# A change to a kernel

A Trainium2 kernel in raw Bass. Each change is traced through the code before it is run; then its result is given, and at the end why.

## The inputs

From the reference program:

~~~python
kernel_name = 'mk_xattn_ffn_d2_seqx_r8_2a8dde'
~~~

The reference program's inputs, by name, type and shape:

~~~text
x: float32 [2, 512, 128]
ctx_1024: float32 [2, 154, 128]
mask_BxS2_bk0: bool [2, 154]
L0_xattn_Wq: float32 [128, 128]
L0_xattn_bq: float32 [128]
L0_xattn_Wk: float32 [128, 128]
L0_xattn_bk: float32 [128]
L0_xattn_Wv: float32 [128, 128]
L0_xattn_bv: float32 [128]
L0_xattn_Wo: float32 [128, 128]
L0_xattn_bo: float32 [128]
L0_xattn_gamma: float32 [128]
L0_xattn_beta: float32 [128]
L0_ffn_wf: float32 [128, 128]
L0_ffn_uf: float32 [128, 128]
L0_ffn_bf: float32 [128]
L0_ffn_wi: float32 [128, 128]
L0_ffn_ui: float32 [128, 128]
L0_ffn_bi: float32 [128]
L0_ffn_wc: float32 [128, 128]
L0_ffn_uc: float32 [128, 128]
L0_ffn_bc: float32 [128]
L0_ffn_wo: float32 [128, 128]
L0_ffn_uo: float32 [128, 128]
L0_ffn_bo: float32 [128]
L0_ffn_in_c: float32 [128]
L1_xattn_Wq: float32 [128, 128]
L1_xattn_bq: float32 [128]
L1_xattn_Wkv: float32 [128, 256]
L1_xattn_bkv: float32 [256]
L1_xattn_Wo: float32 [128, 128]
L1_xattn_bo: float32 [128]
L1_ffn_Wg: float32 [128, 8]
L1_ffn_bg: float32 [8]
L1_ffn_W1: float32 [8, 128, 256]
L1_ffn_b1: float32 [8, 256]
L1_ffn_W2: float32 [8, 256, 128]
L1_ffn_b2: float32 [8, 128]
~~~

## The kernel

This version passes the check below. Parts that the changes do not touch are left out, as marked.

~~~python
from contextlib import ExitStack
import concourse.bass as bass
from concourse import mybir
P = 128
NB = 2
NJ = 4
T = NJ * P
TK = 154
KB = 32
TKP = P + KB
KR = TK - P
H = 16
HD = P // H
# ... lines 14 to 32 stand in the diff
U8 = mybir.dt.uint8
U32 = mybir.dt.uint32
ALU = mybir.AluOpType
ACT = mybir.ActivationFunctionType
AX = mybir.AxisListType
W_FFN = ("wf", "wi", "wc", "uf", "ui", "uc", "wo", "uo")
C_BQ0, C_BF, C_BI, C_BC, C_INC, C_BOF, C_BK1, C_BQ1, C_B1 = 0, 1, 2, 3, 4, 5, 6, 7, 8
N_COLS = C_B1 + E * HC
# ... lines 41 to 58 left out
def two_blocks(nc, x, ctxt, mask, w_ctx, w_l0, w_ffn, w_l1, cols, rows, w1, w2, b2, out):
    with ExitStack() as ctx:
        def sb(name, shape, dt=F32):
            return ctx.enter_context(nc.sbuf_tensor(name, shape, dt))
        bank = [ctx.enter_context(nc.psum_tensor(f"bank{i}", [P, 512], F32)) for i in range(8)]
        def sem(name):
            return ctx.enter_context(nc.semaphore(name))
        x_t = sb("x_t", [P, NB, NJ, P])
# ... lines 67 to 73 stand in the diff
        w3_s = sb("w3_s", [P, 2 * P + E])
        col = sb("col", [P, N_COLS])
# ... lines 76 to 84 left out
        b2_part = sb("b2_part", [3 * E, 3, P], BF16)
# ... lines 86 to 92 stand in the diff
        iota_f = sb("iota_f", [P, E])
# ... lines 94 to 107 left out
        k0 = sb("k0", [P, NB, 2, P])
# ... lines 109 to 126 left out
        NPR = 2 * (HG + 1)
        prob = sb("prob", [P, NPR, T])
        g_act = prob[:, 0:NB * 3].rearrange("p (b g) t -> p b g t", b=NB)
# ... lines 130 to 137 left out
        s_n = a_n
# ... lines 139 to 159 stand in the diff
        o_f = z_f
# ... lines 161 to 188 left out
        ld_ctx = sem("ld_ctx")
        ld_row = sem("ld_row")
        ld_col = sem("ld_col")
# ... lines 192 to 195 left out
        ld_w3 = sem("ld_w3")
# ... lines 197 to 199 left out
        consts_ready = sem("consts_ready")
# ... lines 201 to 203 left out
        r_ready = sem("r_ready")
# ... lines 205 to 211 stand in the diff
        pad_ready = sem("pad_ready")
# ... lines 213 to 216 left out
        rstd_ready = sem("rstd_ready")
# ... lines 218 to 224 stand in the diff
        v0_ready = sem("v0_ready")
        v1_ready = sem("v1_ready")
        kv0_mm = sem("kv0_mm")
# ... lines 228 to 235 stand in the diff
        a_f_ready = sem("a_f_ready")
# ... lines 237 to 257 left out
        s_ready = sem("s_ready")
# ... lines 259 to 273 stand in the diff
        o_ev_ready = sem("o_ev_ready")
# ... lines 275 to 309 left out
        UPB = H + HQ
        UNITS = [(hq, i) for hq in range(HQ) for i in range(HG + 1)]
        UNITS_ALL = NB * UPB
# ... lines 313 to 338 stand in the diff
            return n != NB * E - 1 and (c == 0 or n % 2 == 0 or n < E)
        def lo_counts(n):
            at = [lo_on_pool(v // HC, v % HC) for v in range(n)]
            return sum(at), n - sum(at)
        block = ctx.enter_context(nc.Block())
        @block.sync
        def _(sp):
            for b in range(NB):
                sp.dma_start(x_t[:, b], x[b].rearrange("(p j) d -> p j d", j=NJ)).then_inc(ld_x[b], 16)
            sp.dma_start(row[:], rows.partition_broadcast(P)).then_inc(ld_row, 16)
            sp.dma_start(w0_s[:], w_l0).then_inc(ld_w0, 16)
            sp.dma_start(wf_s[:], w_ffn).then_inc(ld_wf, 16)
            sp.dma_start(w3_s[:], w_l1).then_inc(ld_w3, 16)
            for p in range(3):
# ... lines 353 to 384 stand in the diff
            sp.wait_ge(stored, 16 * len(OUT))
        @block.gpsimd
        def _(pool):
            steps = [0]
            def link(ins):
                steps[0] += 1
                ins.then_inc(pool_step, 1)
                pool.wait_ge(pool_step, steps[0])
# ... lines 393 to 395 left out
            pool.memset(m_half[:], -0.5).then_inc(consts_ready, 1)
            pool.tensor_copy(ident_b[:], ident[:]).then_inc(consts_ready, 1)
            pool.iota(iota_u[:], pattern=[[1, E]], base=0, channel_multiplier=0).then_inc(consts_ready, 1)
            pool.wait_ge(consts_ready, 3)
# ... lines 400 to 407 left out
            def weight_lo(k):
                pool.wait_ge(w_hi, k + 1)
                w, h, lo = (w1_s, w1_h, w1_l) if k < 4 else (w2_s, w2_h, w2_l)
                s = slice(2 * (k % 4), 2 * (k % 4) + 2)
                pool.tensor_tensor(lo[:, s], w[:, s], h[:, s].bitcast(F32), ALU.subtract).then_inc(w_lo, 1)
            def add_rows(dst, src, off, b, done):
                v = row[:, off:off + P].rearrange("p (o d) -> p o d", o=1).broadcast_to([P, NJ, P])
                pool.tensor_tensor(dst[:, b], src[:, b], v, ALU.add).then_inc(done, 1)
            for b in range(NB):
                rstd_of(LN_X, b)
            pool.wait_ge(ld_row, 16)
# ... lines 419 to 429 stand in the diff
                add_rows(y_t, a_n, R_BO0, b, a_bo_ready)
# ... lines 431 to 435 left out
            for b in range(NB):
# ... lines 437 to 440 left out
                for g in range(HG):
                    q = slice(KB * g, KB * g + KB)
                    whole = v1[q, b, 1].rearrange("p (q g d) -> p q g d", g=HG, d=HD)[:, :, g]
                    link(pool.tensor_tensor(v_b[q, b, :, GW * g:GW * g + HD], whole,
# ... lines 445 to 450 stand in the diff
            pool.dma_start(w2_s[:], w2.rearrange("e (c p) d -> p e c d", p=P)).then_inc(ld_w2, 16)
# ... lines 452 to 464 left out
            pool.tensor_tensor(b2_part[:, 2], b2_r[:], b2_part[:, 1], ALU.subtract).then_inc(b2_ready, 1)
# ... lines 466 to 487 left out
        def _(act):
# ... lines 489 to 492 left out
            def copy_out(src, dst, ready, n, done):
                act.wait_ge(ready, n)
                nc.scalar.activation(dst, src, ACT.Copy).then_inc(done, 1)
            def weight_hi(k):
                act.wait_ge(ld_w1 if k < 4 else ld_w2, 16)
                w, h = (w1_s, w1_h) if k < 4 else (w2_s, w2_h)
                s = slice(2 * (k % 4), 2 * (k % 4) + 2)
                nc.scalar.activation(h[:, s], w[:, s], ACT.Copy).then_inc(w_hi, 1)
# ... lines 501 to 504 left out
            def normalise(n, b, src, dst, ready, first=NJ_DVE):
                act.wait_ge(mean_rstd_ready, n * NB + b + 1)
                for j in range(first, NJ):
                    last = nc.scalar.activation(dst[:, b, j], src(b, j), ACT.Identity,
                                                bias=mean_rstd[:, n, b, j:j + 1], scale=rstd[:, n, b, j:j + 1])
# ... lines 510 to 513 left out
            def query_exp(b):
# ... lines 515 to 520 left out
                nc.scalar.activation(q_e[:, b], q_m[:, b], ACT.Exp, scale=-1.0).then_inc(q0_exp, 1)
            def denominator(b):
                act.wait_ge(kv0_ready, b + 1)
                act.wait_ge(q0_ready, b + 1)
                nc.scalar.activation(den[:, b], q0[:, b], ACT.Identity, bias=eps_den[:],
                                     scale=kv0[:, b, P:P + 1]).then_inc(den_ready, 1)
            act.wait_ge(eps_ready, 1)
            nc.scalar.activation(exp_warm[:], eps_den[0:1, :], ACT.Exp)
            for b in range(NB):
# ... lines 530 to 539 stand in the diff
            denominator(0)
# ... lines 541 to 545 left out
            nc.scalar.activation(uo_half[:], wf_s[:, 7 * P:8 * P], ACT.Copy, scale=0.5).then_inc(uo_ready, 1)
            for k in range(4):
# ... lines 548 to 559 stand in the diff
                    if step == 0 and g == 2:
                        copy_out(bank[7][:], z_f[:, 1], z_tr, 2, z_f_ready)
                    act.wait_ge(gates_mm, 3 * step + g + 1)
                    nc.scalar.activation(g_act[:, step, g], bank[3 * step + g][:], ACT.Tanh,
                                         bias=bias[:, g:g + 1], scale=1.0 if g == 2 else 0.5).then_inc(gates_act, 1)
            for b in range(NB):
                act.wait_ge(h_mm, b + 1)
                nc.scalar.activation(h_f[:, b], bank[b][:], ACT.Tanh, bias=col[:, C_BOF:C_BOF + 1],
# ... lines 568 to 582 stand in the diff
                    act.wait_ge(pv_mm, pv_done(u - NPR))
                nc.scalar.activation(prob[:, u % NPR], bank[RING[u % 4]][:], ACT.Exp).then_inc(prob_ready, 1)
            def group_out(m):
                b, hq = divmod(m, HQ)
                act.wait_ge(pv_mm, pv_done(b * UPB + hq * (HG + 1) + HG))
                nc.scalar.activation(o_ev[b][hq], bank[PV[m % 2]][:], ACT.Copy).then_inc(o_ev_ready, 1)
            def tail(b, piece):
# ... lines 590 to 592 left out
                elif piece == T_IN:
                    copy_out(first, e_h[:, b], e_tr, b + 1, e_h_ready)
                    nc.scalar.activation(e_f[:, b], first, ACT.Copy).then_inc(e_f_ready, 1)
# ... lines 596 to 601 left out
            def spread_comb(n):
# ... lines 603 to 606 left out
                nc.scalar.activation(comb_b[:, n % NCB], bank[XP[b][1]][:], ACT.Copy).then_inc(comb_b_ready, 1)
            def hidden(n):
                b, e = divmod(n, E)
                for c in range(HC):
# ... lines 611 to 619 left out
                    nc.scalar.activation(hid[:, g % NH], bank[RING[g % 4]][:], ACT.Relu,
                                         bias=col[:, C_B1 + v:C_B1 + v + 1], scale=1.0).then_inc(hid_full, 1)
            def hidden_hi(n):
# ... lines 623 to 636 stand in the diff
                if late == HG and m >= 0:
                    group_out(m)
                if u - UPB in UNIT_ACT:
                    tail(*UNIT_ACT[u - UPB])
# ... lines 641 to 657 left out
        def _(pe):
# ... lines 659 to 662 left out
            pe.wait_ge(ld_ctx, 32)
            pe.wait_ge(pad_ready, 1)
            for b in range(NB):
# ... lines 666 to 669 left out
                pe.matmul(bank[2 + b][:, 0:3 * P], ctx_rep[:, b], wc_s[:, 0:3 * P], start=True, stop=True)\
                  .then_inc(ctx_b_mm, 1)
            pe.wait_ge(consts_ready, 3)
            for b in range(NB):
# ... lines 674 to 689 stand in the diff
            def numerator(b):
# ... lines 691 to 702 left out
            pe.wait_ge(v1_ready, NB)
# ... lines 704 to 714 stand in the diff
            for step in range(NB):
# ... lines 716 to 736 left out
            for b in range(NB):
                pe.wait_ge(h_act, b + 1)
                for j in range(NJ):
                    last = pe.transpose(bank[6 + b][:, j * P:(j + 1) * P], h_f[:, b, j * P:(j + 1) * P], ident[:])
# ... lines 741 to 799 stand in the diff
                m = b * HQ + hq
                o = bank[PV[m % 2]]
                if i < HG - 1:
                    return
                pe.wait_ge(prob_ready, u + 1)
# ... lines 805 to 813 stand in the diff
                else:
                    last = pe.matmul(o[:], v_b[:, b, hq], prob[:, u % NPR], start=False, stop=True)
                last.then_inc(pv_mm, 1)
            def tail(b, piece):
                first, second = (bank[i] for i in TB)
                if piece <= T_NORM3:
                    hq = piece - T_NORM0
# ... lines 821 to 830 stand in the diff
                        last = pe.transpose(bank[TB[hq % 2]][:, j * P:(j + 1) * P],
                                            o_ev[b][hq][:, j * P:(j + 1) * P], ident[:])
# ... lines 833 to 842 left out
                elif piece == T_IN:
                    pe.wait_ge(e_ready, b + 1)
                    pe.wait_ge(o_normed, HQ + 1)
# ... lines 846 to 903 left out
            def y_turn(k):
                b, tiles, to = OUT[k]
                pe.wait_ge(y_f_ready, k + 1)
# ... lines 907 to 919 stand in the diff
                if u == UNITS_ALL + 2:
# ... lines 921 to 946 left out
        def _(dve):
            steps = [0]
            def link(ins):
                steps[0] += 1
                ins.then_inc(dve_step, 1)
                dve.wait_ge(dve_step, steps[0])
            def ln_stats(n, b, src):
# ... lines 954 to 959 left out
                dve.tensor_scalar(vare[:, n, b], mv[:, n, b, :, 1], EPS_LN, None, ALU.add).then_inc(var_ready, 1)
                dve.tensor_scalar(neg_mean[:, n, b], mv[:, n, b, :, 0], -1.0, None, ALU.mult).then_inc(mean_ready, 1)
# ... lines 962 to 969 left out
                return ap.rearrange("p (j d) -> p j d", j=NJ)
# ... lines 971 to 978 stand in the diff
            dve.wait_ge(ld_ctx, 32)
            for g in range(HG):
                last = dve.tensor_copy(ctx_rep[:, :, g], ctx_t[:, :, P:TKP])
# ... lines 982 to 984 left out
            dve.wait_ge(ld_col, 16)
            dve.tensor_scalar(bq0_1[:], col[:, C_BQ0:C_BQ0 + 1], 1.0, None, ALU.add)
            dve.tensor_scalar(bq0_neg[:], col[:, C_BQ0:C_BQ0 + 1], -1.0, None, ALU.mult).then_inc(bq0_ready, 1)
            link(dve.memset(v_b[:], 0.0))
            dve.memset(v_a[:, :, :, HD:HD + 1], 1.0)
            for g in range(HG):
# ... lines 991 to 998 stand in the diff
                dve.tensor_tensor(k0_b[:, b, 0], bank[b][:, 0:P], row[:, R_BK0:R_BK0 + P], ALU.add)
                dve.wait_ge(ctx_b_mm, b + 1)
                link(dve.tensor_tensor(k0_b[:, b, 1], bank[2 + b][:, 0:P], row[:, R_BK0:R_BK0 + P], ALU.add))
                dve.tensor_scalar(k0_m[:, b], k0_b[:, b], 0.0, None, ALU.min).then_inc(k0_neg, 1)
                dve.tensor_tensor(v0[:, b, 0, 0:P], bank[b][:, P:2 * P], row[:, R_BV0:R_BV0 + P], ALU.add)
                dve.tensor_tensor(v0[:, b, 1, 0:P], bank[2 + b][:, P:2 * P], row[:, R_BV0:R_BV0 + P],
                                  ALU.add).then_inc(v0_ready, 1)
            def keys_phi(b):
                dve.wait_ge(k0_exp, b + 1)
                dve.scalar_tensor_tensor(out=k0[:, b], in0=k0_b[:, b], scalar=1.0, in1=k0_e[:, b],
                                         op0=ALU.add, op1=ALU.max).then_inc(k0_ready, 1)
# ... lines 1010 to 1037 left out
            def residual(b):
                dve.wait_ge(att0_mm, b + 1)
                dve.wait_ge(a_bo_ready, b + 1)
                dve.tensor_tensor(y_t[:, b], by_tile(bank[4 + b][:]), y_t[:, b], ALU.add).then_inc(r_ready, 1)
# ... lines 1042 to 1045 left out
            dve.tensor_tensor(gate0[:, 2:3], bank[1][:, 2:3], col[:, C_BC:C_BC + 1], ALU.add)
            dve.tensor_scalar(gate0[:, 0:1], bank[1][:, 0:1], col[:, C_BF:C_BF + 1], 0.5, ALU.add, ALU.mult)
# ... lines 1048 to 1053 stand in the diff
            for j in range(NJ):
                last = dve.scalar_tensor_tensor(out=r_t[:, 0, j], in0=y_t[:, 0, j],
# ... lines 1056 to 1073 left out
            for step in range(NB):
# ... lines 1075 to 1083 left out
                dve.scalar_tensor_tensor(out=cell[:, step], in0=g_i[:, step], scalar=0.5 if step == 0 else 1.0,
                                         in1=g_f[:, step], op0=ALU.mult, op1=ALU.add).then_inc(cell_ready, 1)
                dve.wait_ge(cell_ready, step + 1)
            for b in range(NB):
                dve.wait_ge(h_tr, b + 1)
                dve.tensor_tensor(x2[:, b], by_tile(bank[6 + b][:]), x1[:, b], ALU.add).then_inc(x2_ready, 1)
                dve.wait_ge(x2_ready, b + 1)
# ... lines 1091 to 1120 stand in the diff
                    hq = piece - T_NORM0
                    dve.wait_ge(o_turned, b * HQ + hq + 1)
                    view = bank[TB[hq % 2]][:].rearrange("p (n c) -> p n c", c=GW)
                    link(dve.reciprocal(rsum[:, b, hq], view[:, :, HD]))
                    f = slice(hq * HG * HD, (hq + 1) * HG * HD)
                    dve.tensor_tensor(o_t[:, b, :, f].rearrange("p j (g d) -> p j g d", d=HD),
                                      view[:, :, 0:HD].rearrange("p (j g) d -> p j g d", j=NJ),
                                      rsum[:, b, hq].rearrange("p (j g o) -> p j g o", j=NJ, o=1)
                                      .broadcast_to([P, NJ, HG, HD]), ALU.mult).then_inc(o_normed, 1)
                    if piece == T_NORM3:
                        dve.wait_ge(o_normed, (b + 1) * HQ)
# ... lines 1132 to 1178 left out
            def hidden(n):
                for c in range(HC):
# ... lines 1181 to 1184 left out
                    dve.tensor_tensor(h, h, comb_b[:, n % NCB], ALU.mult).then_inc(weighted, 1)
                    if c == 0:
                        dve.wait_ge(weighted, g + 1)
                        dve.tensor_copy(hid_h[:, g % NH], h).then_inc(hid_hi[0], 1)
            def hidden_lo(n):
                for c in range(HC):
                    if not lo_on_pool(n, c):
                        g = n * HC + c
                        dve.wait_ge(hid_hi[c], n + 1)
                        dve.tensor_tensor(hid_l[:, g % NH], hid[:, g % NH], hid_h[:, g % NH].bitcast(F32),
                                          ALU.subtract).then_inc(hid_lo_dve, 1)
            def finish(k):
                b, tiles, to = OUT[k]
                dve.wait_ge(y_tr, k + 1)
# ... lines 1199 to 1211 stand in the diff
            for n in range(NB * E + 1):
# ... lines 1213 to 1222 left out
def kernel(**inputs):
# ... lines 1224 to 1250 left out
    for name, v in laid.items():
        v = np.ascontiguousarray(v)
        arrays[f"in_{name}"] = v
        args.append(nc.dram_tensor(f"in_{name}", v.shape, mybir.dt.from_np(v.dtype), kind="ExternalInput").ap())
    args.append(nc.dram_tensor("out_x", (NB, T, P), F32, kind="ExternalOutput").ap())
# ... lines 1256 to 1258 left out
~~~

## The check

Each version is built for the chip and then run in the instruction-level simulator with its race detector on. The run must end, and the outputs must be finite and agree with the reference within bounds. A version can fail by a data race, a semaphore race, a deadlock, NaN or inf, wrong values, a read of memory that it has not written, or a refusal by the build. The simulator fills memory that was never written with NaN and refuses most reads of bytes that still belong to an earlier tile.

## Change 1, to the kernel above

~~~diff
--- before.py
+++ after.py
@@ -14,19 +14,18 @@
 HG = 4
 HQ = H // HG
 GW = 32
-HALVES = ((0, 9), (9, 7))
 E = 8
 HC = 2
-BP = 64
 EPS_LN = 1e-5
 EPS_DEN = 1e-6
-MASKED = -3e38
+MASKED = -1.75 * 2.0 ** 127
 QK_SCALE = float(HD) ** -0.5
-SLOTS = ((0, 0), (0, 1), (1, 0), (1, 1), (0, 2), (2, 0))
-ROW_MASK = len(SLOTS) * HD
-ROW_MAX = ROW_MASK + 1
-ROWS_SCORE = ROW_MASK + 1
-ROWS_ALL = ROW_MAX + 3
+QB = HG * HD
+ROW_ONE = 3 * QB
+ROW_MAX = ROW_ONE + HG
+ROWS_SCORE = ROW_ONE + 1
+ROWS_ALL = ROW_MAX + 2 * HG
+NMW = ROWS_ALL - ROW_ONE
 F32 = mybir.dt.float32
 F32R = mybir.dt.float32r
 BF16 = mybir.dt.bfloat16
@@ -67,7 +66,7 @@
         ctx_t = sb("ctx_t", [P, NB, TKP])
         ctx_rep = sb("ctx_rep", [P, NB, HG, KB])
         mask_u = sb("mask_u", [1, NB, TKP], U8)
-        mask_b = sb("mask_b", [1, NB, TKP], BF16)
+        mask_f = sb("mask_f", [1, NB, TKP])
         wc_s = sb("wc_s", [P, 4 * P])
         w0_s = sb("w0_s", [P, 2 * P])
         wf_s = sb("wf_s", [P, 8 * P])
@@ -86,7 +85,9 @@
         pick_e = sb("pick_e", [3 * E, E, P], BF16)
         ident = sb("ident", [P, P])
         ident_b = sb("ident_b", [P, P], BF16)
-        ones_b = sb("ones_b", [3, T], BF16)
+        head_of = sb("head_of", [P, HG])
+        bias_q = sb("bias_q", [ROW_ONE, HQ])
+        bias_k = sb("bias_k", [ROW_ONE, HQ])
         exp_warm = sb("exp_warm", [1, 1])
         m_half = sb("m_half", [P, NJ])
         iota_u = sb("iota_u", [P, E], U32)
@@ -139,21 +140,25 @@
         s_f = a_f
         q1 = q_m
         q_r1 = q_e
-        hid_h = sb("hid_h", [P, NB * 3, T], F32R)
-        hid_l = sb("hid_l", [P, NB * 3, T], F32R)
-        q_part = g_act[:, 0].bitcast(BF16).rearrange("p s (b t) -> p b s t", b=NB)
-        q_stack = sb("q_stack", [P, H, T], BF16)
-        k1 = g_act[:, 0, 1, 0:NB * TKP].rearrange("p (b k) -> p b k", b=NB)
-        k_r1 = g_act[:, 0, 2, 0:NB * TKP].rearrange("p (b k) -> p b k", b=NB)
-        k_part = g_act[:, 1, 1].bitcast(BF16)[:, 0:NB * 3 * TKP].rearrange("p (b s k) -> p b s k", b=NB, s=3)
-        k_stack = sb("k_stack", [P, H, TKP], BF16)
+        hid_hl = sb("hid_hl", [P, 2, NB * 3, T], F32R)
+        hid_h, hid_l = hid_hl[:, 0], hid_hl[:, 1]
+        kz = hid_hl[:].rearrange("p b n t -> p b (n t)")[:, :, 0:H * TKP]\
+            .rearrange("p b (q g k) -> p b q g k", q=HQ, g=HG)
+        kz_t = hid_hl[:].rearrange("p b n t -> p b (n t)")[:, :, H * TKP:H * TKP + HQ * P]\
+            .rearrange("p b (q g k) -> p b q g k", q=HQ, g=HG)
+        q_s = sb("q_s", [P, NB, HQ, T], F32R)
+        wq_r = sb("wq_r", [P, HQ, 3, QB])
+        wk_r = sb("wk_r", [P, HQ, 3, QB])
+        ident_r = sb("ident_r", [P, HQ, 3, QB])
+        k_f = prob[:, NB * 3:NB * 3 + 3].rearrange("p n t -> p (n t)")[:, 0:NB * HQ * TKP]\
+            .rearrange("p (b q k) -> p b q k", b=NB, q=HQ)
+        k_hi = q_s[:, 0].rearrange("p q t -> p (q t)")[:, 0:NB * HQ * TKP]\
+            .rearrange("p (b q k) -> p b q k", b=NB, q=HQ)
         v1 = k0_m
         v_a = sb("v_a", [P, NB, H, GW])
         v_b = sb("v_b", [P, NB, HQ, HG * GW])
-        nmax = sb("nmax", [P, NB, NJ, H])
-        nm_r1 = sb("nm_r1", [P, NB, NJ, H])
-        nm_part = [sb(f"nm_part{k}", [P, NB, NJ, 3, n], BF16) for k, (_, n) in enumerate(HALVES)]
-        nm_f = [sb(f"nm_f{k}", [3 * n, T], BF16) for k, (_, n) in enumerate(HALVES)]
+        nmax = sb("nmax", [P, NB, HQ, NJ * HG])
+        nm_part = sb("nm_part", [P, NB, HQ, NJ, NMW], F32R)
         o_ev = ((q_m[:, 0], q_m[:, 1], q_e[:, 0], q_e[:, 1]), (a_f[:, 0], a_f[:, 1], cell[:, 0], cell[:, 1]))
         rsum = sb("rsum", [P, NB, HQ, NJ * HG])
         o_t = z_n
@@ -205,7 +210,12 @@
         bq0_ready = sem("bq0_ready")
         v_pad = sem("v_pad")
         v_ready = sem("v_ready")
-        k1_ready = sem("k1_ready")
+        kf_ready = sem("kf_ready")
+        kz_ready = sem("kz_ready")
+        k_masked = [sem(f"k_masked{b}") for b in range(NB)]
+        head_ready = sem("head_ready")
+        blocks_ready = sem("blocks_ready")
+        bias_ready = sem("bias_ready")
         den_ready = sem("den_ready")
         rden_ready = sem("rden_ready")
         b2_ready = sem("b2_ready")
@@ -218,7 +228,7 @@
         mean_rstd_ready = sem("mean_rstd_ready")
         ctx_a_mm = sem("ctx_a_mm")
         ctx_b_mm = sem("ctx_b_mm")
-        k1_mm = sem("k1_mm")
+        k_mm = sem("k_mm")
         k0_neg = sem("k0_neg")
         k0_exp = sem("k0_exp")
         k0_ready = sem("k0_ready")
@@ -228,8 +238,6 @@
         kv0_ready = sem("kv0_ready")
         gate_c_mm = sem("gate_c_mm")
         gate_c_ready = sem("gate_c_ready")
-        k_parts = sem("k_parts")
-        k_stacked = [sem(f"k_stacked{b}") for b in range(NB)]
         a_ready = sem("a_ready")
         a_ready_act = sem("a_ready_act")
         a_tr = sem("a_tr")
@@ -259,15 +267,15 @@
         s_ready_act = sem("s_ready_act")
         s_tr = sem("s_tr")
         s_f_ready = sem("s_f_ready")
-        q1_mm = sem("q1_mm")
-        q_parts = sem("q_parts")
-        q_stacked = [sem(f"q_stacked{b}") for b in range(NB)]
+        q_mm = sem("q_mm")
+        q_hi = sem("q_hi")
+        q_lo = sem("q_lo")
+        q_one = sem("q_one")
         score_mm = sem("score_mm")
         max_taken = sem("max_taken")
         nm_parts = sem("nm_parts")
         nm_tr = sem("nm_tr")
         nm_f_ready = sem("nm_f_ready")
-        nm_stacked = [[sem(f"nm_stacked{b}_{k}") for k in range(2)] for b in range(NB)]
         st_mm = sem("st_mm")
         prob_ready = sem("prob_ready")
         pv_mm = sem("pv_mm")
@@ -313,26 +321,32 @@
         RING = (0, 1, 6, 7)
         PV = (4, 5)
         TB = (2, 3)
+        K_BANK = (0, 2, 3, 7)
         XP = ((4, 5), (2, 3))
         OUT = ((0, slice(0, NJ), XP[0][1]), (1, slice(0, NJ // 2), XP[1][1]), (1, slice(NJ // 2, NJ), XP[0][0]))
-        GROUPS = [(b, k, j, g, min(3, h0 + n - g)) for b in range(NB) for k, (h0, n) in enumerate(HALVES)
-                  for j in range(NJ) for g in range(h0, h0 + n, 3)]
-        END = [[sum(v[:2] <= (b, k) for v in GROUPS) for k in range(2)] for b in range(NB)]
+        GROUPS = [(b, q, t, min(3, NJ * HG - t)) for b in range(NB) for q in range(HQ) for t in range(0, NJ * HG, 3)]
+        GPQ = len(GROUPS) // (NB * HQ)
+        Q_BANK = (6, 7, 4, 5)
         ITEMS = []
-        for n in range(END[0][0], len(GROUPS)):
-            ITEMS.append(n)
-            for b in range(NB):
-                for k in range(2):
-                    if n + 1 == END[b][k] + 3:
-                        ITEMS.append((b, k))
-        ITEMS.append((1, 1))
-        ALONE = 7
-        PER_UNIT = {u: 1 + (u % 2 if u < UPB else 0) for u in range(UNITS_ALL)}
+        for n in range(len(GROUPS)):
+            ITEMS.append(("score", n))
+            if n >= GPQ and n % GPQ == 0:
+                ITEMS.append(("max", n // GPQ - 1))
+            if n // GPQ in (1, 2, 3, 4) and n % GPQ == 3:
+                ITEMS.append(("query", HQ + n // GPQ - 1))
+        ITEMS.append(("max", NB * HQ - 1))
+        ALONE = GPQ + 2
+        PER_HQ = (3, 2, 3, 2, 3)
+        def items_upto(u):
+            return min(len(ITEMS), ALONE + (u + 1) // len(PER_HQ) * sum(PER_HQ) + sum(PER_HQ[:(u + 1) % len(PER_HQ)]))
         def items_after(u):
-            lo = ALONE + sum(PER_UNIT[v] for v in range(u)) if u >= 0 else 0
-            return range(lo, min(len(ITEMS), lo + (PER_UNIT[u] if u >= 0 else ALONE)))
-        def bank_of(n):
-            return RING[n % 4] if n < END[0][0] else TB[ITEMS.index(n) % 2]
+            return range(items_upto(u - 1) if u >= 0 else 0, items_upto(u))
+        for u in range(0, UNITS_ALL, HG + 1):
+            assert ITEMS.index(("max", u // (HG + 1))) < items_upto(u - 1)
+        def item_bank(item):
+            return bank[TB[ITEMS.index(item) % 2]]
+        def query_bank(m):
+            return bank[Q_BANK[m]] if m < HQ else item_bank(("query", m))
         def pv_done(u):
             return u // (HG + 1) * 2 + (2 if u % (HG + 1) == HG else 1)
         def lo_on_pool(n, c):
@@ -353,32 +367,11 @@
                 sp.dma_start(b2_s[p * E:(p + 1) * E], b2).then_inc(ld_b2, 16)
             sp.dma_start(w1_s[:], w1.rearrange("e d h -> d e h")).then_inc(ld_w1, 16)
             sp.wait_ge(mask_ready, 1)
-            for b in range(NB):
-                sp.dma_start(q_stack[BP * b + ROW_MASK:BP * b + ROW_MASK + 1],
-                             ones_b[0:1, :].rearrange("p (o t) -> p o t", o=1).broadcast_to([1, H, T]))\
-                  .then_inc(q_stacked[b], 16)
-                sp.dma_start(k_stack[BP * b + ROW_MAX:BP * b + ROW_MAX + 3],
-                             ones_b[:, 0:TKP].rearrange("p (o t) -> p o t", o=1).broadcast_to([3, H, TKP]))\
-                  .then_inc(k_stacked[b], 16)
-            sp.wait_ge(k_parts, 1)
-            for b in range(NB):
-                for s, (_, kp) in enumerate(SLOTS):
-                    sp.dma_start(k_stack[BP * b + HD * s:BP * b + HD * s + HD], k_part[:, b, kp])\
-                      .then_inc(k_stacked[b], 16)
-                sp.dma_start(k_stack[BP * b + ROW_MASK:BP * b + ROW_MASK + 1],
-                             mask_b[0:1, b:b + 1, :].broadcast_to([1, H, TKP])).then_inc(k_stacked[b], 16)
-            for b in range(NB):
-                for part in range(3):
-                    sp.wait_ge(q_parts, 3 * b + part + 1)
-                    for s, (qp, _) in enumerate(SLOTS):
-                        if qp == part:
-                            sp.dma_start(q_stack[BP * b + HD * s:BP * b + HD * s + HD], q_part[:, b, qp])\
-                              .then_inc(q_stacked[b], 16)
-            for b in range(NB):
-                for k, (h0, n) in enumerate(HALVES):
-                    sp.wait_ge(nm_f_ready, 2 * b + k + 1)
-                    sp.dma_start(q_stack[BP * b + ROW_MAX:BP * b + ROW_MAX + 3, h0:h0 + n], nm_f[k][:])\
-                      .then_inc(nm_stacked[b][k], 16)
+            sp.wait_ge(kz_ready, 2 * HG)
+            for b in range(NB):
+                for dst, k0 in ((kz, 0), (kz_t, P)):
+                    sp.dma_start(dst[ROW_ONE:ROW_ONE + 1, b].rearrange("p q g k -> p (q g) k").bitcast(F32),
+                                 mask_f[0:1, b:b + 1, k0:TKP].broadcast_to([1, H, TKP - k0])).then_inc(k_masked[b], 16)
             for k, (b, tiles, _) in enumerate(OUT):
                 sp.wait_ge(res_ready, k + 1)
                 sp.dma_start(out[b].rearrange("(p j) d -> p j d", j=NJ)[:, tiles], res[:, b, tiles]).then_inc(stored, 16)
@@ -419,11 +412,15 @@
             for b in range(NB):
                 pool.wait_ge(ld_x[b], 16)
                 add_rows(x_beta, x_t, R_BETA, b, x_beta_ready)
-            pool.wait_ge(k1_ready, 1)
-            link(pool.tensor_copy(k_part[:, :, 0], k1[:]))
-            link(pool.tensor_tensor(k_r1[:], k1[:], k_part[:, :, 0], ALU.subtract))
-            link(pool.tensor_copy(k_part[:, :, 1], k_r1[:]))
-            pool.tensor_tensor(k_part[:, :, 2], k_r1[:], k_part[:, :, 1], ALU.subtract).then_inc(k_parts, 1)
+            def three_blocks(dst, w):
+                for k in range(3):
+                    pool.tensor_copy(dst[:, :, k].rearrange("p q (d g) -> p q d g", g=HG),
+                                     w.rearrange("p (d q g) -> p q d g", q=HQ, g=HG)).then_inc(blocks_ready, 1)
+            three_blocks(ident_r, ident[:])
+            pool.wait_ge(ld_ctx, 32)
+            three_blocks(wk_r, wc_s[:, 3 * P:4 * P])
+            pool.wait_ge(ld_w3, 16)
+            three_blocks(wq_r, w3_s[:, 0:P])
             for b in range(NB):
                 pool.wait_ge(a_ready, b + 1)
                 pool.wait_ge(a_ready_act, b + 1)
@@ -445,6 +442,18 @@
                                             bv[q, 1].rearrange("p (q g d) -> p q g d", g=HG, d=HD)[:, :, g],
                                             ALU.add))
             pool.memset(v_done[:], 0.0).then_inc(v_ready, 1)
+            pool.memset(q_s[ROW_ONE:ROW_ONE + 1].bitcast(F32), 1.0).then_inc(q_one, 1)
+            link(pool.memset(k_f[ROW_ONE:ROWS_ALL], 1.0))
+            pool.wait_ge(kf_ready, HQ)
+            link(pool.tensor_copy(k_hi[2 * QB:3 * QB], k_f[2 * QB:3 * QB]))
+            link(pool.tensor_tensor(k_f[2 * QB:3 * QB], k_f[2 * QB:3 * QB], k_hi[2 * QB:3 * QB].bitcast(F32),
+                                    ALU.subtract))
+            pool.wait_ge(head_ready, 1)
+            for g in range(HG):
+                pool.tensor_scalar(kz[0:ROWS_ALL, :, :, g], k_f[0:ROWS_ALL], head_of[0:ROWS_ALL, g:g + 1],
+                                   1.0, ALU.mult, ALU.mult).then_inc(kz_ready, 1)
+                pool.tensor_scalar(kz_t[0:ROWS_ALL, :, :, g], k_f[0:ROWS_ALL, :, :, P:TKP],
+                                   head_of[0:ROWS_ALL, g:g + 1], 1.0, ALU.mult, ALU.mult).then_inc(kz_ready, 1)
             for k in range(0, 4):
                 weight_lo(k)
             pool.wait_ge(w_lo, 4)
@@ -530,10 +539,6 @@
                 normalise(LN_X, b, lambda b, j: x_t[:, b, j], a_n, a_ready_act)
             key_exp(0)
             copy_out(bank[6][:], a_f[:, 0], a_tr, 1, a_f_ready)
-            act.wait_ge(k1_mm, 1)
-            act.wait_ge(ld_col, 16)
-            nc.scalar.activation(k1[:], bank[5][:, 0:NB * TKP].rearrange("p (b k) -> p b k", b=NB), ACT.Identity,
-                                 bias=col[:, C_BK1:C_BK1 + 1], scale=1.0).then_inc(k1_ready, 1)
             query_exp(0)
             key_exp(1)
             copy_out(bank[7][:], a_f[:, 1], a_tr, 2, a_f_ready)
@@ -548,12 +553,16 @@
                 weight_hi(k)
             act.wait_ge(r_ready, 2)
             normalise(LN_R, 1, lambda b, j: y_t[:, b, j], y_t, y_ready, 0)
+            act.wait_ge(bias_ready, 1)
+            for q in range(HQ):
+                act.wait_ge(k_mm, q + 1)
+                src = bank[K_BANK[q]][0:ROW_ONE, 0:NB * TKP].rearrange("p (b k) -> p b k", b=NB)
+                nc.scalar.activation(k_f[0:ROW_ONE, :, q], src, ACT.Identity, bias=bias_k[:, q:q + 1],
+                                     scale=QK_SCALE).then_inc(kf_ready, 1)
             for b in range(NB):
                 normalise(LN_X1, b, lambda b, j: x1[:, b, j], z_n, z_ready_act)
                 if b == 0:
                     copy_out(bank[6][:], z_f[:, 0], z_tr, 1, z_f_ready)
-            for b in range(NB):
-                act.wait_ge(k_stacked[b], 16 * (len(SLOTS) + 2))
             for step in range(NB):
                 bias = gate0 if step == 0 else gate1
                 for g in range(3):
@@ -568,15 +577,18 @@
                                      scale=1.0).then_inc(h_act, 1)
             for b in range(NB):
                 normalise(LN_X2, b, lambda b, j: x2[:, b, j], s_n, s_ready_act)
-                copy_out(bank[2 + b][:], s_f[:, b], s_tr, b + 1, s_f_ready)
-            for k in range(4, 8):
-                weight_hi(k)
-            def max_out(b, k):
-                n = 3 * HALVES[k][1]
-                if b == 1:
-                    act.wait_ge(nm_stacked[0][k], 16)
-                src = bank[TB[ITEMS.index((b, k)) % 2]]
-                copy_out(src[0:n, 0:T // 2].bitcast(BF16), nm_f[k][:], nm_tr, 2 * b + k + 1, nm_f_ready)
+                if b == 0:
+                    copy_out(bank[2][:], s_f[:, 0], s_tr, 1, s_f_ready)
+            def query_hi(m):
+                b, q = divmod(m, HQ)
+                act.wait_ge(q_mm, m + 1)
+                nc.scalar.activation(q_s[0:ROW_ONE, b, q], query_bank(m)[0:ROW_ONE], ACT.Identity,
+                                     bias=bias_q[:, q:q + 1], scale=1.0).then_inc(q_hi, 1)
+            def max_out(m):
+                b, q = divmod(m, HQ)
+                act.wait_ge(nm_tr, m + 1)
+                nc.scalar.activation(q_s[ROW_ONE:ROWS_ALL, b, q], item_bank(("max", m))[ROW_ONE:ROWS_ALL], ACT.Copy)\
+                  .then_inc(nm_f_ready, 1)
             def exps(u):
                 act.wait_ge(st_mm, u + 1)
                 if u >= NPR:
@@ -623,14 +635,23 @@
                 g = n * HC + 1
                 act.wait_ge(weighted, g + 1)
                 nc.scalar.activation(hid_h[:, g % NH], hid[:, g % NH], ACT.Copy).then_inc(hid_hi[1], 1)
-            act.wait_ge(q_stacked[1], 16 * (len(SLOTS) + 1))
+            act.wait_ge(kz_ready, 2 * HG)
+            query_hi(0)
+            copy_out(bank[3][:], s_f[:, 1], s_tr, 2, s_f_ready)
+            for m in range(1, HQ):
+                query_hi(m)
             for u in range(-1, UNITS_ALL + LAG + 1):
                 if 0 <= u < UNITS_ALL:
                     exps(u)
                 if u < UNITS_ALL:
                     for i in items_after(u):
-                        if isinstance(ITEMS[i], tuple):
-                            max_out(*ITEMS[i])
+                        kind, m = ITEMS[i]
+                        if kind == "max":
+                            max_out(m)
+                        elif kind == "query":
+                            query_hi(m)
+                if u in (4, 9, 14, 19):
+                    weight_hi(4 + u // 5)
                 if u == UNITS_ALL + 2:
                     hidden(0)
                 m, late = divmod(u - LAG - 1, HG + 1)
@@ -674,16 +695,11 @@
                 pe.wait_ge(a_ready, b + 1)
                 pe.wait_ge(a_ready_act, b + 1)
                 transposes(bank[6 + b], a_n[:, b], a_tr)
-                if b == 0:
-                    pe.matmul(bank[5][:, 0:NB * TKP], wc_s[:, 3 * P:4 * P], ctx_t[:], start=True, stop=True)\
-                      .then_inc(k1_mm, 1)
                 pe.wait_ge(ld_w0, 16)
                 pe.wait_ge(a_f_ready, b + 1)
                 pe.matmul(bank[6 + b][:], w0_s[:, 0:P], a_f[:, b], start=True, stop=True).then_inc(q0_mm, 1)
                 pe.wait_ge(k0_ready, b + 1)
                 pe.wait_ge(v0_ready, b + 1)
-                if b == 1:
-                    pe.wait_ge(k1_ready, 1)
                 o = bank[4 + b][:, 0:P + 1]
                 pe.matmul(o, k0[:, b, 0], v0[:, b, 0], start=True, stop=False)
                 pe.matmul(o, k0[0:KR, b, 1], v0[0:KR, b, 1], start=False, stop=True).then_inc(kv0_mm, 1)
@@ -704,11 +720,20 @@
             pe.wait_ge(ld_wf, 16)
             pe.wait_ge(ld_col, 16)
             for g in range(3):
-                last = pe.matmul(bank[1][:, g:g + 1], wf_s[:, (3 + g) * P:(4 + g) * P], col[:, C_INC:C_INC + 1],
-                                 start=True, stop=True)
+                pe.matmul(bank[1][:, g:g + 1], wf_s[:, (3 + g) * P:(4 + g) * P], col[:, C_INC:C_INC + 1],
+                          start=True, stop=True)
+            pe.wait_ge(blocks_ready, 9)
+            for q in range(HQ):
+                last = pe.matmul(bank[1][0:ROW_ONE, 8 + 2 * q:10 + 2 * q], ident_r[:, q].rearrange("p k c -> p (k c)"),
+                                 col[:, C_BK1:C_BK1 + 2], start=True, stop=True)
             last.then_inc(gate_c_mm, 1)
             project(1)
+            for q in range(HQ):
+                pe.matmul(bank[K_BANK[q]][0:ROW_ONE, 0:NB * TKP], wk_r[:, q].rearrange("p k c -> p (k c)"),
+                          ctx_t[:],
+                          start=True, stop=True).then_inc(k_mm, 1)
             pe.wait_ge(gate_c_ready, 1)
+            pe.wait_ge(kf_ready, HQ)
             pe.wait_ge(z_ready, 1)
             pe.wait_ge(z_ready_act, 1)
             transposes(bank[6], z_n[:, 0], z_tr)
@@ -741,59 +766,58 @@
                 last.then_inc(h_tr, 1)
             pe.wait_ge(gates_act, 6)
             pe.wait_ge(ld_w3, 16)
-            for b in range(NB):
+            def query(m):
+                b, q = divmod(m, HQ)
+                pe.wait_ge(s_f_ready, b + 1)
+                pe.matmul(query_bank(m)[0:ROW_ONE], wq_r[:, q].rearrange("p k c -> p (k c)"), s_f[:, b],
+                          start=True, stop=True)\
+                  .then_inc(q_mm, 1)
+            def turn_in(b):
                 pe.wait_ge(s_ready, b + 1)
                 pe.wait_ge(s_ready_act, b + 1)
                 transposes(bank[2 + b], s_n[:, b], s_tr)
-                pe.wait_ge(s_f_ready, b + 1)
-                pe.matmul(bank[4 + b][:], w3_s[:, 0:P], s_f[:, b], start=True, stop=True).then_inc(q1_mm, 1)
+            turn_in(0)
+            query(0)
+            query(1)
+            turn_in(1)
+            query(2)
+            query(3)
             def scores(n):
-                b, _, j, h0, nh = GROUPS[n]
-                for i in range(nh):
-                    last = pe.matmul(bank[bank_of(n)][:, i * TK:(i + 1) * TK],
-                                     q_stack[BP * b:BP * b + ROWS_SCORE, h0 + i, j * P:(j + 1) * P],
-                                     k_stack[BP * b:BP * b + ROWS_SCORE, h0 + i, 0:TK], start=True, stop=True)
+                b, q, t0, nt = GROUPS[n]
+                o = item_bank(("score", n))
+                if n % GPQ == 0:
+                    pe.wait_ge(q_lo, b * HQ + q + 1)
+                for j in range(t0 // HG, (t0 + nt - 1) // HG + 1):
+                    lo, hi = max(t0, j * HG), min(t0 + nt, (j + 1) * HG)
+                    last = pe.matmul(o[:, (lo - t0) * TK:(hi - t0) * TK].rearrange("p (g k) -> p g k", k=TK),
+                                     q_s[0:ROWS_SCORE, b, q, j * P:(j + 1) * P],
+                                     kz[0:ROWS_SCORE, b, q, lo - j * HG:hi - j * HG, 0:TK], start=True, stop=True)
                 last.then_inc(score_mm, 1)
-            def max_turn(b, k):
-                pe.wait_ge(nm_parts, 2 * b + k + 1)
-                nm_ps = bank[TB[ITEMS.index((b, k)) % 2]][0:3 * HALVES[k][1], 0:T // 2].bitcast(BF16)
+            def max_turn(m):
+                b, q = divmod(m, HQ)
+                pe.wait_ge(nm_parts, m + 1)
                 for j in range(NJ):
-                    last = pe.transpose(nm_ps[:, j * P:(j + 1) * P], nm_part[k][:, b, j], ident_b[:])
+                    last = pe.matmul(item_bank(("max", m))[ROW_ONE:ROWS_ALL, j * P:(j + 1) * P],
+                                     nm_part[:, b, q, j].bitcast(F32), ident[:], start=True, stop=True)
                 last.then_inc(nm_tr, 1)
+            def wait_item(i):
+                kind, m = ITEMS[i]
+                pe.wait_ge({"score": max_taken, "max": nm_f_ready, "query": q_lo}[kind], m + 1)
             def item(i):
                 if i >= 2:
-                    before = ITEMS[i - 2]
-                    if isinstance(before, tuple):
-                        pe.wait_ge(nm_f_ready, 2 * before[0] + before[1] + 1)
-                    else:
-                        pe.wait_ge(max_taken, before + 1)
-                it = ITEMS[i]
-                if isinstance(it, tuple):
-                    max_turn(*it)
-                else:
-                    if it == END[0][1]:
-                        pe.wait_ge(q_stacked[1], 16 * (len(SLOTS) + 1))
-                        pe.wait_ge(k_stacked[1], 16 * (len(SLOTS) + 2))
-                    scores(it)
+                    wait_item(i - 2)
+                kind, m = ITEMS[i]
+                {"score": scores, "max": max_turn, "query": query}[kind](m)
             def st(u):
                 b, n = divmod(u, UPB)
                 hq, i = UNITS[n]
-                pe.wait_ge(nm_stacked[b][0], 16)
-                if hq * HG + (i if i < HG else HG - 1) >= HALVES[1][0]:
-                    pe.wait_ge(nm_stacked[b][1], 16)
-                if u < 4:
-                    pe.wait_ge(max_taken, END[0][0])
-                else:
+                pe.wait_ge(nm_f_ready, b * HQ + hq + 1)
+                if u >= 4:
                     pe.wait_ge(prob_ready, u - 3)
-                o = bank[RING[u % 4]]
-                if i < HG:
-                    last = pe.matmul(o[:], k_stack[BP * b:BP * b + ROWS_ALL, hq * HG + i, 0:P],
-                                     q_stack[BP * b:BP * b + ROWS_ALL, hq * HG + i], start=True, stop=True)
-                else:
-                    for g in range(HG):
-                        last = pe.matmul(o[KB * g:KB * g + KB], k_stack[BP * b:BP * b + ROWS_ALL, hq * HG + g, P:TKP],
-                                         q_stack[BP * b:BP * b + ROWS_ALL, hq * HG + g], start=True, stop=True)
-                last.then_inc(st_mm, 1)
+                elif u >= 2:
+                    pe.wait_ge(q_lo, u - 1)
+                keys = kz[0:ROWS_ALL, b, hq, i, 0:P] if i < HG else kz_t[0:ROWS_ALL, b, hq].rearrange("p g k -> p (g k)")
+                pe.matmul(bank[RING[u % 4]][:], keys, q_s[0:ROWS_ALL, b, hq], start=True, stop=True).then_inc(st_mm, 1)
             def pv(u):
                 b, n = divmod(u, UPB)
                 hq, i = UNITS[n]
@@ -805,9 +829,7 @@
                 if i == HG - 1:
                     if m == 0:
                         pe.wait_ge(v_ready, 1)
-                        pe.wait_ge(q_parts, 3 * NB)
-                    if m >= 2:
-                        pe.wait_ge(o_ev_ready, m - 1)
+                    pe.wait_ge(*((o_ev_ready, m - 1) if m >= 2 else (q_lo, 3 + m)))
                     for g in range(HG):
                         last = pe.matmul(o[GW * g:GW * g + GW], v_a[:, b, hq * HG + g], prob[:, (u - i + g) % NPR],
                                          start=True, stop=False)
@@ -821,10 +843,9 @@
                     pe.wait_ge(o_ev_ready, b * HQ + hq + 1)
                     if b == 1 and hq < 3:
                         pe.wait_ge((o_f_ready, gap_ready, comb_f_ready)[hq], 1)
-                    if b == 0 and hq == 0:
-                        pe.wait_ge(max_taken, len(GROUPS))
-                    if b == 0 and hq == 1:
-                        pe.wait_ge(nm_f_ready, 2 * NB)
+                    if b == 0 and hq < 2:
+                        for i in (-2, -1):
+                            wait_item(i)
                     if hq >= 2:
                         pe.wait_ge(o_normed, b * HQ + hq - 1)
                     for j in range(NJ):
@@ -907,13 +928,10 @@
                 for j in range(tiles.start, tiles.stop):
                     last = pe.transpose(bank[to][:, j * P:(j + 1) * P], y_f[:, b, j * P:(j + 1) * P], ident[:])
                 last.then_inc(y_tr, 1)
-            pe.wait_ge(q_stacked[0], 16 * (len(SLOTS) + 1))
-            pe.wait_ge(k_stacked[0], 16 * (len(SLOTS) + 2))
             pe.wait_ge(x2_ready, NB)
-            for n in range(END[0][0]):
-                if n >= 4:
-                    pe.wait_ge(max_taken, n - 3)
-                scores(n)
+            pe.wait_ge(q_one, 1)
+            for b in range(NB):
+                pe.wait_ge(k_masked[b], 32)
             for u in range(-1, UNITS_ALL + LAG):
                 if 0 <= u < UNITS_ALL:
                     st(u)
@@ -971,8 +989,9 @@
             dve.memset(ctx_t[:, :, TK:TKP], 0.0).then_inc(pad_ready, 1)
             dve.memset(eps_den[:], EPS_DEN).then_inc(eps_ready, 1)
             dve.memset(v0[:, :, :, P:P + 1], 1.0)
-            dve.memset(ones_b[:], 1.0)
-            link(dve.memset(mask_b[:], MASKED))
+            link(dve.memset(mask_f[:], MASKED))
+            link(dve.memset(nm_part[:].bitcast(F32), 0.0))
+            dve.memset(nm_part[:, :, :, :, 0:1].bitcast(F32), 1.0)
             link(dve.memset(v_a[:], 0.0))
             dve.wait_ge(ld_x[0], 16)
             ln_stats(LN_X, 0, x_t[:, 0])
@@ -991,8 +1010,11 @@
                 last = dve.memset(v_b[KB * g:KB * g + KB, :, :, GW * g + HD:GW * g + HD + 1], 1.0)
             last.then_inc(v_pad, 1)
             dve.wait_ge(ld_mask, 16)
-            dve.tensor_scalar(mask_b[:, :, 0:TK], mask_u[:, :, 0:TK], MASKED, None, ALU.mult)\
+            dve.tensor_scalar(mask_f[:, :, 0:TK], mask_u[:, :, 0:TK], MASKED, None, ALU.mult)\
                .then_inc(mask_ready, 1)
+            dve.wait_ge(consts_ready, 3)
+            dve.tensor_reduce(head_of[:], ident[:].rearrange("p (c g) -> p g c", g=HG), AX.X, ALU.add)\
+               .then_inc(head_ready, 1)
             dve.wait_ge(ld_row, 16)
             def keys_values(b):
                 dve.wait_ge(ctx_a_mm, b + 1)
@@ -1048,6 +1070,9 @@
             dve.tensor_scalar(gate0[:, 1:2], bank[1][:, 1:2], col[:, C_BI:C_BI + 1], 0.5, ALU.add, ALU.mult)
             dve.tensor_scalar(gate1[:, 0:2], col[:, C_BF:C_BF + 2], 0.5, None, ALU.mult)
             dve.tensor_copy(gate1[:, 2:3], col[:, C_BC:C_BC + 1])
+            turned = bank[1][0:ROW_ONE, 8:8 + 2 * HQ].rearrange("p (q c) -> p q c", c=2)
+            dve.tensor_scalar(bias_k[:], turned[:, :, 0], QK_SCALE, None, ALU.mult)
+            dve.tensor_copy(bias_q[:], turned[:, :, 1]).then_inc(bias_ready, 1)
             dve.tensor_scalar(c0_half[:], col[:, C_INC:C_INC + 1], 0.5, None, ALU.mult).then_inc(gate_c_ready, 1)
             residual(1)
             gamma = row[:, R_GAMMA:R_GAMMA + P].rearrange("p (o d) -> p o d", o=1).broadcast_to([P, NJ, P])
@@ -1091,30 +1116,25 @@
                 ln_stats(LN_X2, b, x2[:, b])
             for b in range(NB):
                 ln_apply(LN_X2, b, x2, s_n, NJ_DVE).then_inc(s_ready, 1)
-            for b in range(NB):
-                dve.wait_ge(q1_mm, b + 1)
-                link(dve.tensor_scalar(q1[:, b], bank[4 + b][:], col[:, C_BQ1:C_BQ1 + 1], QK_SCALE, ALU.add,
-                                       ALU.mult))
-                dve.tensor_copy(q_part[:, b, 0], q1[:, b]).then_inc(q_parts, 1)
-                dve.wait_ge(q_parts, 3 * b + 1)
-                link(dve.tensor_tensor(q_r1[:, b], q1[:, b], q_part[:, b, 0], ALU.subtract))
-                dve.tensor_copy(q_part[:, b, 1], q_r1[:, b]).then_inc(q_parts, 1)
-                dve.wait_ge(q_parts, 3 * b + 2)
-                dve.tensor_tensor(q_part[:, b, 2], q_r1[:, b], q_part[:, b, 1], ALU.subtract).then_inc(q_parts, 1)
+            def query_lo(m):
+                b, q = divmod(m, HQ)
+                rows = slice(QB, 2 * QB)
+                dve.wait_ge(q_hi, m + 1)
+                dve.scalar_tensor_tensor(out=q_s[rows, b, q], in0=query_bank(m)[rows], scalar=bias_q[rows, q:q + 1],
+                                         in1=q_s[rows, b, q].bitcast(F32), op0=ALU.add, op1=ALU.subtract)\
+                   .then_inc(q_lo, 1)
             def maximum(n):
-                b, k, j, h0, nh = GROUPS[n]
+                b, q, t0, nt = GROUPS[n]
                 dve.wait_ge(score_mm, n + 1)
-                src = bank[bank_of(n)][:, 0:nh * TK]
-                dve.tensor_reduce(nmax[:, b, j, h0:h0 + nh], src.rearrange("p (h k) -> p h k", k=TK),
+                src = item_bank(("score", n))[:, 0:nt * TK]
+                dve.tensor_reduce(nmax[:, b, q, t0:t0 + nt], src.rearrange("p (h k) -> p h k", k=TK),
                                   AX.X, ALU.max, negate=True).then_inc(max_taken, 1)
-                if n + 1 == END[b][k]:
-                    h0, nh = HALVES[k]
-                    whole, rest, part = nmax[:, b, :, h0:h0 + nh], nm_r1[:, b, :, h0:h0 + nh], nm_part[k][:, b]
+                if n % GPQ == GPQ - 1:
+                    whole = nmax[:, b, q].rearrange("p (j g) -> p j g", g=HG)
+                    hi, lo = (nm_part[:, b, q, :, HG * (1 + k):HG * (2 + k)] for k in range(2))
                     dve.wait_ge(max_taken, n + 1)
-                    link(dve.tensor_copy(part[:, :, 0], whole))
-                    link(dve.tensor_tensor(rest, whole, part[:, :, 0], ALU.subtract))
-                    link(dve.tensor_copy(part[:, :, 1], rest))
-                    dve.tensor_tensor(part[:, :, 2], rest, part[:, :, 1], ALU.subtract).then_inc(nm_parts, 1)
+                    link(dve.tensor_copy(hi, whole))
+                    dve.tensor_tensor(lo, whole, hi.bitcast(F32), ALU.subtract).then_inc(nm_parts, 1)
             def tail(b, piece):
                 first, second = (bank[i] for i in TB)
                 if piece <= T_NORM3:
@@ -1199,13 +1219,18 @@
                 dve.tensor_tensor(res[:, b, tiles], by_tile(bank[to][:])[:, tiles], x3[:, b, tiles], ALU.add)\
                    .then_inc(res_ready, 1)
             dve.tensor_copy(iota_f[:], iota_u[:])
-            for n in range(END[0][0]):
-                maximum(n)
+            query_lo(0)
             for u in range(-1, UNITS_ALL + LAG):
                 if u < UNITS_ALL:
                     for i in items_after(u):
-                        if not isinstance(ITEMS[i], tuple):
-                            maximum(ITEMS[i])
+                        kind, m = ITEMS[i]
+                        if kind == "score":
+                            maximum(m)
+                            if m == GPQ - 1:
+                                for k in range(1, HQ):
+                                    query_lo(k)
+                        elif kind == "query":
+                            query_lo(m)
                 if u - UPB in UNIT_DVE:
                     tail(*UNIT_DVE[u - UPB])
             tail(1, T_NORM3)
~~~

### Trace

1. Hunks in order.
- Constants: QB = 32, ROW_ONE = 96, ROW_MAX = 100, ROWS_SCORE = 97, ROWS_ALL = 108, NMW = 12; MASKED is now -1.75·2^127.
- Buffers: bf16 stacks go; `mask_f`, `head_of`, `bias_q`, `bias_k`, `hid_hl`, `q_s`, `wq_r`, `wk_r`, `ident_r`, `nm_part` arrive; `kz`/`kz_t` view `hid_hl`, `k_f` views `prob`, `k_hi` views `q_s`.
- Semaphores: `kf_ready`, `kz_ready`, `k_masked`, `blocks_ready`, `bias_ready`, `head_ready`, `k_mm`, `q_mm`, `q_hi`, `q_lo`, `q_one`.
- Schedule: 6 groups per quad, ITEMS alternate over TB = (2, 3); Q_BANK = (6, 7, 4, 5), K_BANK = (0, 2, 3, 7).
- Sync: the mask row goes into `kz`. Pool: weight replication, then `kz`. ACT: `k_f`, `query_hi`, `max_out`, `weight_hi` moved. PE: K, query, score, max and st matmuls. DVE: `query_lo`, `maximum`, bias and constant set-up.

2. Space and views. Removed: 16384 (`q_stack`) + 5120 + 1024 + 640 + 512 + 768 + 2048 = 26496 bytes. Added: 16384 (`q_s`) + 4608 (three block tensors) + 1536 (`nm_part`) + 1280 + 48 = 23856. `hid_hl` holds 2·3072 fp32 where the two old tensors did. Space shrinks. Per b, `kz` takes 16·160 = 2560 and `kz_t` 512, ending exactly at 3072. `k_f` needs 1280 of 1536, and `k_hi` 1280 of 2048.

3. Is the row arithmetic right? `three_blocks` gives columns (d, g) three times, so row p < 96 belongs to head p % 4. `head_of` sums `ident` over c, giving 1 where p % 4 == g. Rows 100..103 and 104..107 carry the high and low maximum for g = 0..3, and 100 % 4 = 0, so the selector matches. Rows 97..99 of `kz` may be nonzero, but the query side holds `nm_part` columns 1..3, which are 0. Row 96 gets the mask against 1.0. Query rows are hi, lo, hi; key rows are hi, hi, lo. The scale sits on the key once, bias included. The values agree.

4. Do the new starts and operands fit? Start partitions are 0, 32, 64 and 96. Pool touches only SBUF. `query_lo` reads one PSUM tensor at 32 and SBUF at 32. A score output is at most 3·154 = 462 columns, under 512. The max turn writes rows 96..107 from a 12-column stationary operand. No illegal operand appears.

5. Key construction. Pool waits `kf_ready` 4, writes `k_hi` on rows 64..95 and then the low part in place, each under `link`. `head_ready` 1 covers `head_of`. Eight `kz_ready` increments follow; sync waits for 8 and writes row 96. Each `k_masked[b]` receives two DMAs, 32 in all, and PE waits for 32. ACT waits `kz_ready` 8 before writing `q_s`, which covers the `k_hi` alias and the `k_f` read before `prob` reuse. Memory here is ordered.

6. Could the `blocks_ready` wait cycle? The nine copies wait for constants, `ld_ctx`, `ld_w3` and earlier Pool work. PE then gives `gate_c_mm`; DVE gives `bias_ready`; ACT waits for that, then for `k_mm`, which PE increments after `project(1)`; PE waits `kf_ready` 4 afterwards. No cycle is visible. What last used banks 2, 3 and 7 before the K matmuls depends on bodies that are left out; no finding rests there.

7. Schedule. `items_upto(-1)` is 8. For quad k ≤ 4, `("max", k)` is item 8k + 7, against 8 + 13k available: 7 < 8 at k = 0, 39 < 60 at k = 4. Quad 7 is item 59, against the cap of 60. The assert holds.

8. Query banks. Banks 6 and 7 held h transposes. Both `x2` reads precede the first `s_ready` in DVE's order, and `query(0)` follows `s_f_ready` 1. Banks 4 and 5 follow `gates_act` 6. For st, u = 2 waits `q_lo` 1 and u = 3 waits `q_lo` 2, freeing banks 6 and 7. For pv, m = 0 waits `q_lo` 3 and m = 1 waits 4, freeing banks 4 and 5. These close.

9. Who frees the TB banks before the first items? `turn_in(0)` transposes into bank 2, `turn_in(1)` into bank 3. ACT reads them by `copy_out(bank[2][:], s_f[:, 0], s_tr, 1, ...)` and, later, `copy_out(bank[3][:], s_f[:, 1], s_tr, 2, s_f_ready)`.
Item 0 is score 0 in bank 2. It waits `q_lo` 1, which comes through `q_mm` 1, and `query(0)` waits `s_f_ready` 1. Bank 2 has been read.

10. Item 1 is score 1 in `bank[TB[1 % 2]]`, bank 3. `item(1)` skips `wait_item` because `if i >= 2`; `scores(1)` skips its wait because 1 % 6 != 0. Does an earlier PE wait cover `s_f_ready` 2? `query(2)` and `query(3)` look like candidates, but `divmod(2, 4)` and `divmod(3, 4)` both give b = 0, so they wait only for `s_f_ready` 1. The first query with b = 1 is m = 4, an item after score 9.

11. Does `q_lo` 1 imply it? ACT's order is `query_hi(0)`, then the bank 3 copy, then `query_hi(1..3)`. `query_hi(0)` raises `q_hi` to 1, DVE runs `query_lo(0)` and raises `q_lo` to 1, and PE may issue score 0 and score 1. The bank 3 copy comes after the `q_hi` increment, so nothing in this chain includes it. `x2_ready`, `q_one` and `k_masked` do not either: `k_masked` follows `kz_ready`, which comes before the copy. `max_taken` is first demanded at item 2.
So the ACT read of bank 3 and the PE write of bank 3 columns 0..461 are unordered, on the same partitions. The Trainium skill's PSUM page says two engines on one bank and quadrant are not arbitrated and must be semaphore-guarded. In time the copy may well finish first, but no semaphore says so.

12. Remaining places. `max_out` rewrites row 96 only after all scores of that quad, through `nm_parts` and `nm_tr`. Later items wait two back on the matching semaphore. `hid_hl` is rewritten only after the last st. `weight_hi(4..7)` at u = 4, 9, 14, 19 feeds Pool without a return wait seen. No further fault.

13. The fault met is the missing wait between ACT's copy of bank 3 into `s_f[:, 1]` and score 1's write to bank 3. The order is absent on every schedule, so a race detector should report it even if the timing happens to be benign. Construction and values otherwise hold. Forecast: a data race on PSUM bank 3.

Verdict before the run: it fails with a data race (chance of passing: 9 in 100).

### Result

The version failed with a data race.

~~~text
PsumBankConflict: PSUM bank conflict (core 0): Activation READ(bank3) and the earlier PE WRITE(bank3) both use PSUM bank 3, partitions 0-31, and nothing orders them: the earlier instruction is PE instruction #83 and engine Activation is only synchronized with PE instructions through #78.
Prior Instruction I-942 :  PE Matmult out=[dt.float32@bank3_set+154:[[512, 128], [1, 308]]] in=[dt.float32r@hid_hl_set:[[6144, 97], [160, 2], [1, 154]], dt.float32r@q_s_set+128:[[4096, 97], [1, 128]]] start_tensor_calc=True stop_tensor_calc=True tile_size=(128, 128) tile_position=(0, 0)  update:S[score_mm]++1
Current Instruction I-413 : ACT Activation wait:S[s_tr]>=2 out=[dt.float32@a_f_set+512:[[1024, 128], [1, 512]]] in=[dt.float32@bank3_set:[[512, 128], [1, 512]], 0, 1, 0] func=ActivationFunctionType.Copy  update:S[s_f_ready]++1
~~~

## Trying a fix

Steps 10, 11 and 13 found it. I-942 is score 1's second matmul, 308 columns from 154 in bank 3; I-413 is the copy waiting for `s_tr` 2. PE needs `s_f_ready` 2 before `item(1)`; one wait ahead of the item loop supplies it and keeps ACT's order.

~~~diff
--- before.py
+++ after.py
@@ -931,4 +931,5 @@
             pe.wait_ge(x2_ready, NB)
             pe.wait_ge(q_one, 1)
+            pe.wait_ge(s_f_ready, NB)
             for b in range(NB):
                 pe.wait_ge(k_masked[b], 32)
~~~

Both increments of `s_f_ready` now precede every item, so score 1 follows the bank 3 copy. No cycle arises: that copy needs only `s_tr` 2, `kz_ready` 8 and `q_mm` 1, all supplied before this wait by PE or by Pool work that does not need it. Counts and space stay the same. The remaining risk is a fault later in the item schedule, in the tails or in left-out lines, that this race hid. Chance of passing: 85 in 100.

The patched version passed the check.

The run confirms that `pe.wait_ge(s_f_ready, NB)` orders score 1 after ACT's bank 3 copy, and that no second fault shows in the check; the patched version was not run on a chip. The patch cures the fault and keeps the change. It gives up one permitted overlap: score 0, which uses bank 2, now waits for the bank 3 copy too. The same wait inside `item` for i = 1 alone would keep that overlap.

## Why change 1 failed

The rule comes from the checker's message and the Trainium skill's PSUM page: two engines on one bank and quadrant need an ordering semaphore. Before the change, the removed loop waited for `s_f_ready` b + 1 for both b ahead of any score.

A chip is exposed as well: the skill page says colliding accesses raise an error and mostly give readers wrong data. An early score would also overwrite the source of `s_f[:, 1]`.

The trace in hindsight. Steps 10 and 11 decided it, and they hold. The recounts hold too: 26496 and 23856 bytes, `("max", k)` at 8k + 7 for k ≤ 4, the last item at 59, and columns 0..461. Step 6 left open the earlier use of banks 2, 3 and 7, which rested on left-out bodies. The patched version, which adds one PE wait ahead of the item loop, settles that doubt for the check. It also settles the key construction, the schedule and the values there.

To carry over. When a PE work list moves onto PSUM banks that earlier work used, check that each of its first items, which skip the reuse wait, is ordered after the last access that another engine makes to that item's own bank.
